# Softmax normalisation of the block-transposed attention probabilities moved from GpSimd to VectorE

A Trainium2 kernel in raw Bass, reviewed for correctness before it was run.

## The reference

~~~python
import numpy as np
import jax
import jax.numpy as jnp
def _softmax(x, axis=-1):
    return jax.nn.softmax(x, axis=axis)
def _gelu(x):
    return jax.nn.gelu(x, approximate=True)
def _silu(x):
    return jax.nn.silu(x)
def _sigmoid(x):
    return jax.nn.sigmoid(x)
def _layernorm(x, axis=-1, eps=1e-05):
    m = jnp.mean(x, axis=axis, keepdims=True)
    v = jnp.var(x, axis=axis, keepdims=True)
    return (x - m) / jnp.sqrt(v + eps)
def _scatter_add(tgt, idx, src, axis=0):
    return tgt.at[idx].add(src)
def _segment_sum(src, seg, n):
    return jax.ops.segment_sum(src, seg, n)
kernel_name = 'mk_adj_seq_d2_adj_r2_f191fb'
def setup_inputs(seed: int=0):
    np.random.seed(seed)
    _w = jnp.asarray
    def _rec_inputs():
        import jax
        import jax.numpy as jnp
        _gk = jax.random.key(seed)
        x = -0.0005207 + 1.001 * jax.random.normal(jax.random.fold_in(_gk, 1), (64, 128, 256), jnp.float32)
        _a = jax.random.bernoulli(jax.random.fold_in(_gk, 2), 0.0625, (64, 128, 128))
        _a = jnp.logical_or(_a, jnp.eye(128, dtype=bool))
        adj = _a.astype(jnp.int32)
        return (x, adj)
    x, adj = _rec_inputs()
    def _L0_gnn_setup():
        import jax, jax.numpy as jnp
        import numpy as np
        B, S, D, H = (2, 1024, 256, 8)
        HD = D // H
        EPS = 1e-05
        def _ln(x, g, b):
            mu = jnp.mean(x, axis=-1, keepdims=True)
            var = jnp.mean((x - mu) ** 2, axis=-1, keepdims=True)
            return (x - mu) * jax.lax.rsqrt(var + EPS) * g + b
        key = jax.random.key(seed)
        ks = jax.random.split(key, 16)
        x = jax.random.normal(ks[0], (B, S, D), dtype=jnp.float32)
        adj = jax.random.randint(ks[1], (B, S, S), 0, 2, dtype=jnp.int32)
        adj = adj.at[:, jnp.arange(S), jnp.arange(S)].set(1)
        edge_attr = jax.random.normal(ks[2], (B, S, S), dtype=jnp.float32)
        sc = 1.0 / np.sqrt(D)
        p = lambda k, shp: jax.random.normal(k, shp, dtype=jnp.float32) * sc
        return {'x': x, 'adj_matrix': adj, 'edge_attr_matrix': edge_attr, 'ln1_g': jnp.ones((D,)), 'ln1_b': jnp.zeros((D,)), 'ln2_g': jnp.ones((D,)), 'ln2_b': jnp.zeros((D,)), 'wq': p(ks[3], (D, D)), 'bq': jnp.zeros((D,)), 'wk': p(ks[4], (D, D)), 'bk': jnp.zeros((D,)), 'wv': p(ks[5], (D, D)), 'bv': jnp.zeros((D,)), 'wo': p(ks[6], (D, D)), 'bo': jnp.zeros((D,)), 'w1': p(ks[7], (D, 4 * D)), 'b1': jnp.zeros((4 * D,)), 'w2': p(ks[8], (4 * D, D)), 'b2': jnp.zeros((D,))}
    _L0_gnn_all = _L0_gnn_setup()
    _L0_gnn_in = {k: v for k, v in _L0_gnn_all.items() if k in ('ln1_g', 'ln1_b', 'ln2_g', 'ln2_b', 'wq', 'bq', 'wk', 'bk', 'wv', 'bv', 'wo', 'bo', 'w1', 'b1', 'w2', 'b2')}
    del _L0_gnn_all
    def _L1_gnn_setup():
        import jax, jax.numpy as jnp
        import numpy as np
        import math
        D = 256
        B, L = (8, 1024)
        EPS = 1e-05
        def layer_norm(y, gamma, beta):
            mu = jnp.mean(y, axis=-1, keepdims=True)
            var = jnp.mean(jnp.square(y - mu), axis=-1, keepdims=True)
            return (y - mu) * jax.lax.rsqrt(var + EPS) * gamma + beta
        key = jax.random.key(seed)
        ks = jax.random.split(key, 8)
        s = 1.0 / math.sqrt(D)
        x = jax.random.normal(ks[0], (B, L, D), dtype=jnp.float32)
        adj = jax.random.randint(ks[1], (B, L, L), 0, 2, dtype=jnp.int32)
        Wq = jax.random.normal(ks[2], (D, D), dtype=jnp.float32) * s
        Wk = jax.random.normal(ks[3], (D, D), dtype=jnp.float32) * s
        Wv = jax.random.normal(ks[4], (D, D), dtype=jnp.float32) * s
        Wo = jax.random.normal(ks[5], (D, D), dtype=jnp.float32) * s
        bo = jnp.zeros((D,), dtype=jnp.float32)
        gamma = jnp.ones((D,), dtype=jnp.float32)
        beta = jnp.zeros((D,), dtype=jnp.float32)
        return {'x': x, 'adj': adj, 'Wq': Wq, 'Wk': Wk, 'Wv': Wv, 'Wo': Wo, 'bo': bo, 'gamma': gamma, 'beta': beta}
    _L1_gnn_all = _L1_gnn_setup()
    _L1_gnn_in = {k: v for k, v in _L1_gnn_all.items() if k in ('Wq', 'Wk', 'Wv', 'Wo', 'bo', 'gamma', 'beta')}
    del _L1_gnn_all
    return {'x': x, 'adj': adj, 'L0_gnn_ln1_g': _L0_gnn_in['ln1_g'], 'L0_gnn_ln1_b': _L0_gnn_in['ln1_b'], 'L0_gnn_ln2_g': _L0_gnn_in['ln2_g'], 'L0_gnn_ln2_b': _L0_gnn_in['ln2_b'], 'L0_gnn_wq': _L0_gnn_in['wq'], 'L0_gnn_bq': _L0_gnn_in['bq'], 'L0_gnn_wk': _L0_gnn_in['wk'], 'L0_gnn_bk': _L0_gnn_in['bk'], 'L0_gnn_wv': _L0_gnn_in['wv'], 'L0_gnn_bv': _L0_gnn_in['bv'], 'L0_gnn_wo': _L0_gnn_in['wo'], 'L0_gnn_bo': _L0_gnn_in['bo'], 'L0_gnn_w1': _L0_gnn_in['w1'], 'L0_gnn_b1': _L0_gnn_in['b1'], 'L0_gnn_w2': _L0_gnn_in['w2'], 'L0_gnn_b2': _L0_gnn_in['b2'], 'L1_gnn_Wq': _L1_gnn_in['Wq'], 'L1_gnn_Wk': _L1_gnn_in['Wk'], 'L1_gnn_Wv': _L1_gnn_in['Wv'], 'L1_gnn_Wo': _L1_gnn_in['Wo'], 'L1_gnn_bo': _L1_gnn_in['bo'], 'L1_gnn_gamma': _L1_gnn_in['gamma'], 'L1_gnn_beta': _L1_gnn_in['beta']}
def reference(x, adj, L0_gnn_ln1_g, L0_gnn_ln1_b, L0_gnn_ln2_g, L0_gnn_ln2_b, L0_gnn_wq, L0_gnn_bq, L0_gnn_wk, L0_gnn_bk, L0_gnn_wv, L0_gnn_bv, L0_gnn_wo, L0_gnn_bo, L0_gnn_w1, L0_gnn_b1, L0_gnn_w2, L0_gnn_b2, L1_gnn_Wq, L1_gnn_Wk, L1_gnn_Wv, L1_gnn_Wo, L1_gnn_bo, L1_gnn_gamma, L1_gnn_beta):
    import jax
    import jax.numpy as jnp
    def _L0_gnn_ref(x, adj_matrix, edge_attr_matrix, ln1_g, ln1_b, ln2_g, ln2_b, wq, bq, wk, bk, wv, bv, wo, bo, w1, b1, w2, b2):
        import jax, jax.numpy as jnp
        import numpy as np
        B, S, D, H = (2, 1024, 256, 8)
        HD = D // H
        EPS = 1e-05
        def _ln(x, g, b):
            mu = jnp.mean(x, axis=-1, keepdims=True)
            var = jnp.mean((x - mu) ** 2, axis=-1, keepdims=True)
            return (x - mu) * jax.lax.rsqrt(var + EPS) * g + b
        b, s, d = x.shape
        residual = x
        nx = _ln(x, ln1_g, ln1_b)
        q = (nx @ wq + bq).reshape(b, s, H, HD).transpose(0, 2, 1, 3)
        k = (nx @ wk + bk).reshape(b, s, H, HD).transpose(0, 2, 1, 3)
        v = (nx @ wv + bv).reshape(b, s, H, HD).transpose(0, 2, 1, 3)
        adjf = adj_matrix.astype(jnp.float32)
        bias = jnp.where(adj_matrix > 0, 0.1 * edge_attr_matrix * adjf, -jnp.inf)[:, None]
        scores = jnp.einsum('bhqd,bhkd->bhqk', q, k) / np.sqrt(HD) + bias
        attn = jax.nn.softmax(scores, axis=-1)
        out = jnp.einsum('bhqk,bhkd->bhqd', attn, v)
        out = out.transpose(0, 2, 1, 3).reshape(b, s, d)
        x1 = residual + (out @ wo + bo)
        n2 = _ln(x1, ln2_g, ln2_b)
        mlp = jax.nn.gelu(n2 @ w1 + b1, approximate=False) @ w2 + b2
        return x1 + mlp
    def _L1_gnn_ref(x, adj, Wq, Wk, Wv, Wo, bo, gamma, beta):
        import jax, jax.numpy as jnp
        import numpy as np
        import math
        D = 256
        B, L = (8, 1024)
        EPS = 1e-05
        def layer_norm(y, gamma, beta):
            mu = jnp.mean(y, axis=-1, keepdims=True)
            var = jnp.mean(jnp.square(y - mu), axis=-1, keepdims=True)
            return (y - mu) * jax.lax.rsqrt(var + EPS) * gamma + beta
        d_out = Wq.shape[1]
        scale = 1.0 / math.sqrt(d_out)
        Q = x @ Wq
        K = x @ Wk
        V = x @ Wv
        sc = jnp.einsum('bld,bmd->blm', Q, K) * scale
        mask = adj == 0
        sc = jnp.where(mask, -jnp.inf, sc)
        all_inf = jnp.all(mask, axis=-1, keepdims=True)
        sc = jnp.where(all_inf, 0.0, sc)
        w = jax.nn.softmax(sc, axis=-1)
        out = jnp.einsum('blm,bmd->bld', w, V)
        y = x + out @ Wo + bo
        return layer_norm(y, gamma, beta)
    x = _L0_gnn_ref(x, adj, adj, L0_gnn_ln1_g, L0_gnn_ln1_b, L0_gnn_ln2_g, L0_gnn_ln2_b, L0_gnn_wq, L0_gnn_bq, L0_gnn_wk, L0_gnn_bk, L0_gnn_wv, L0_gnn_bv, L0_gnn_wo, L0_gnn_bo, L0_gnn_w1, L0_gnn_b1, L0_gnn_w2, L0_gnn_b2)
    x = _L1_gnn_ref(x, adj, L1_gnn_Wq, L1_gnn_Wk, L1_gnn_Wv, L1_gnn_Wo, L1_gnn_bo, L1_gnn_gamma, L1_gnn_beta)
    return x
_drawn_inputs = setup_inputs
def setup_inputs(seed=0):
    import zlib
    import numpy as np
    out = dict(_drawn_inputs(seed))
    spreads = {'L0_gnn_ln1_g': (1.0, 0.2),
     'L0_gnn_ln1_b': (0.0, 0.1),
     'L0_gnn_ln2_g': (1.0, 0.2),
     'L0_gnn_ln2_b': (0.0, 0.1),
     'L0_gnn_bq': (0.0, 0.1),
     'L0_gnn_bk': (0.0, 0.1),
     'L0_gnn_bv': (0.0, 0.1),
     'L0_gnn_bo': (0.0, 0.1),
     'L0_gnn_b1': (0.0, 0.1),
     'L0_gnn_b2': (0.0, 0.1),
     'L1_gnn_bo': (0.0, 0.1),
     'L1_gnn_gamma': (1.0, 0.2),
     'L1_gnn_beta': (0.0, 0.1)}
    factors = {}
    for name, (base, spread) in spreads.items():
        noise = np.random.default_rng([zlib.crc32(name.encode()), seed]).standard_normal(out[name].shape)
        drawn = base * np.exp(spread * noise) if base else spread * noise
        out[name] = jnp.asarray(drawn.astype(out[name].dtype))
    for name, factor in factors.items():
        out[name] = (out[name] * factor).astype(out[name].dtype)
    return out
~~~

## The kernel before

This version passed the check below.

Parts that the change does not touch are left out, as marked.

~~~python
import concourse.bass as bass
from concourse import mybir
from contextlib import ExitStack
GRAPHS, NODES, D = 64, 128, 256
HEADS = 8
HD = D // HEADS
HIDDEN = 4 * D
PER = 4
GROUPS = GRAPHS // PER + 1
TOK = PER * NODES
KT = D // 128
HT = HIDDEN // 128
HPT = 128 // HD
WARM = 10
EPS = 1e-5
SCALE0 = 1.0 / float(HD) ** 0.5
SCALE1 = 1.0 / float(D) ** 0.5
MASKED = -1.0e30
SPLIT = {n: i + 1 for i, n in enumerate(("wk", "wq", "wv", "w1", "w2", "qk1", "vo1"))}
UP_PARTS = ((0, 4), (4, 6), (6, 8))
ALL = slice(None)
def size(g):
# ... lines 23 to 35 left out
def toks(g):
    return slice(0, NODES * size(g))
def of_pair(q):
    return slice(2 * q, 2 * q + 2)
def build(nc, x, adj, ln1_g, ln1_b, ln2_g, ln2_b, wq, bq, wk, bk, wv, bv, wo, bo, w1, b1, w2, b2,
          wq1, wk1, wv1, wo1, bo1, gamma, beta, out):
    f32, f32r, i32 = mybir.dt.float32, mybir.dt.float32r, mybir.dt.int32
    ALU, ACT = mybir.AluOpType, mybir.ActivationFunctionType
# ... lines 44 to 49 left out
    with ExitStack() as ctx:
        def sb(name, shape, dt=f32):
            return ctx.enter_context(nc.sbuf_tensor(name, shape, dt))
        def sem(name):
            return ctx.enter_context(nc.semaphore(name))
# ... lines 55 to 64 left out
        COLS = sum(k for _, _, k in vectors)
# ... lines 66 to 74 left out
        xs = sb("xs", [128, PER, D])
        adj_i = sb("adj_i", [128, PER, NODES], i32)
        pen0 = adj_i[:, :, :].bitcast(f32)
        adj_g = sb("adj_g", [128, PER, NODES])
        adj_f = sb("adj_f", [128, PER, NODES])
        adj_s = sb("adj_s", [128, PER, NODES])
        bias0 = sb("bias0", [128, PER, NODES])
        pen1 = sb("pen1", [128, PER, NODES])
        x_bo = sb("x_bo", [128, PER, D])
        nx = sb("nx", [128, PER, D])
# ... lines 85 to 87 left out
        v = sb("v", [128, PER, HEADS, HD])
        p_s = sb("p_s", [128, HPT, 4, NODES])
        neg_max = sb("neg_max", [128, HPT, 4])
        psum = sb("psum", [128, HPT, 4])
        rsum = sb("rsum", [128, HPT, 4])
        pT = sb("pT", [128, HPT, 4, NODES])
        avT = parts("avT", [128, 4, NODES])
        x1 = sb("x1", [128, PER, D])
        x1_b2 = sb("x1_b2", [128, PER, D])
# ... lines 97 to 102 left out
        vo = sb("vo", [128, PER, D])
        p1 = sb("p1", [128, PER, NODES])
        p1T = sb("p1T", [128, PER, NODES])
        neg_max1 = sb("neg_max1", [128, PER])
        sum1 = sb("sum1", [128, PER])
# ... lines 108 to 111 left out
        usual = {"x2": x2, "y": y, "x2T_f": x2T_f, "x2T": x2T, "tT": tT, "vo": vo, "p1": p1, "p1T": p1T}
        pT_of = (pT, p_s)
        parked = nc.dram_tensor("parked", (2, HPT, NODES // 32, 32, NODES // 32, NODES), f32).ap()
        def by_blocks(g):
            return not (isinstance(g, int) and g < 2)
        def pT_part(g, q, r, place):
            t = pT_of[q]
            return t[:, r, :, 32 * place:32 * place + 32] if by_blocks(g) else t[:, r, place, :]
        def blocks_done(g, q, r):
            return 4 * (pair0(g) - pair0(2) + q) + r + 1
        avT_of = ([a[:, :, :] for a in avT], [h[:, 0, :].rearrange("p (h n) -> p h n", h=4) for h in n2T])
# ... lines 123 to 128 left out
        raw = {"wk": x1[:, 0:KT, :], "wq": x1[:, KT:2 * KT, :], "wv": square(pen1[:, :, :]),
               "wq1": x2[:, 0:KT, :], "wk1": x2[:, KT:2 * KT, :],
               "wv1": square(p1[:, :, :]), "wo1": square(p1T[:, :, :])}
        raw["wo"] = kT[:, :, 2 * NODES:]
        w1_raw = (flat(x2T_f[:, :, :]), flat(tT[:, :, :]))
        w2_raw = (y[:, :, :], vo[:, :, :])
        l1_T = {"wq1": x1_b2[:, 0:KT, :], "wk1": x1_b2[:, KT:2 * KT, :], "wv1": x2[:, KT:2 * KT, :]}
        bv_cols = x1[:, KT, :].rearrange("p (t n) -> p t n", t=KT)
        lns = {n: dict(stats=sb(f"stats{n}", [128, PER, 6]), mv=sb(f"mv{n}", [128, PER, 2]),
                       ve=sb(f"ve{n}", [128, PER]), rstd=sb(f"rstd{n}", [128, PER])) for n in (1, 2, 3, 4)}
        def ln_of(n, g):
            return lns[4 if n == 3 and is_last(g) else n]
        bank = [ctx.enter_context(nc.psum_tensor(f"bank{i}", [128, 512], f32)) for i in range(8)]
        up_bank = (4, 5, 6, 7)
        usual_banks = dict(nx=(0, 1), k=(2, 3), q=(0, 1), v=(6, 7), av=(6, 7), wo=(6, 7), up=up_bank, down=(4, 5),
                           n2=(4, 5), x2=(4, 5), t=(4, 5), s1=5, vo=(6, 7), p1=6, av1=(6, 7))
        own_banks = dict(nx=(0, 1), k=(2, 3), q=(0, 1), v=(6,), av=(0,), wo=(1,), up=(0, 1, 2, 3), down=(0, 1),
                         n2=(2, 3), x2=(2, 3), t=(4, 5), s1=1, vo=(0,), p1=3, av1=(2, 1))
        first_banks = (dict(nx=(6, 7), k=(5, 6), q=(5, 4), v=(6,), av=(0,), wo=(1,), n2=(4, 5), down=(6,), x2=(7, 4),
                            t=(7, 4), s1=5, vo=(6,), p1=7, av1=(6,)),
                       dict(nx=(4, 7), k=(5, 6), q=(5, 4), v=(6, 4), av=(0, 2), wo=(1, 3)),
                       dict(nx=(7, 5), k=(5, 6), q=(5, 6)))
        l1_bank, l1_mm_bank = (4, 6, 5), (7, 4)
        def at(n, g):
            if isinstance(g, int) and g < len(first_banks):
                return first_banks[g].get(n, usual_banks[n])
            return (own_banks if is_last(g) else usual_banks)[n]
        def av1_place(g, b):
            if is_last(g):
                return bank[at("av1", g)[b]][:, 0:D]
            return bank[at("av1", g)[b // 2]][:, D * (b % 2):D * (b % 2) + D]
        up_shift_bank = (6, 7, 7)
        def hidden(g, i):
            return (0, 2, 1, 3, 4, 6, 5, 7)[i] if isinstance(g, int) and g == 0 else i
        def up_place(g, j):
            if isinstance(g, int) and g == 0:
                return bank[up_bank[j // 2]][:, D * (j % 2):D * (j % 2) + D]
            return bank[at("up", g)[j % 4]][:, toks(g)]
        w_load = {n: sem(f"{n}_load") for n in ("wk", "wq", "wv", "wo", "w1", "w2", "l1")}
        vec_load, row_load, bo_load = sem("vec_load"), sem("row_load"), sem("bo_load")
        x0_load, x_load = sem("x0_load"), sem("x_load")
        adj_load = sem("adj_load")
        out_store = sem("out_store")
        dve_half, pool_ident = sem("dve_half"), sem("pool_ident")
        pe_cols, dve_cols = sem("pe_cols"), sem("dve_cols")
        act_hi, dve_lo = sem("act_hi"), sem("dve_lo")
        pe_shift, dve_shift = sem("pe_shift"), sem("dve_shift")
        pe_l1, pe_l1_mm = sem("pe_l1"), sem("pe_l1_mm")
        dve_l1, act_l1 = sem("dve_l1"), sem("act_l1")
        stand_dve, stand_pool = sem("stand_dve"), sem("stand_pool")
        pe_nxT = sem("pe_nxT")
        pe_k, pe_q, pe_v = sem("pe_k"), sem("pe_q"), sem("pe_v")
        pe_s, pe_pT, pe_av, pe_wo = sem("pe_s"), sem("pe_pT"), sem("pe_av"), sem("pe_wo")
        pe_n2T = sem("pe_n2T")
        pe_up, pe_down = sem("pe_up"), sem("pe_down")
        pe_x2T = sem("pe_x2T")
        pe_t, pe_vo = sem("pe_t"), sem("pe_vo")
        pe_s1, pe_p1T, pe_av1 = sem("pe_s1"), sem("pe_p1T"), sem("pe_av1")
        act_nxT = sem("act_nxT")
        act_k, act_q, act_v = sem("act_k"), sem("act_q"), sem("act_v")
        act_p, act_pT = sem("act_p"), sem("act_pT")
        act_attn, act_wo, dve_wo = sem("act_attn"), sem("act_wo"), sem("dve_wo")
        act_n2T = sem("act_n2T")
        act_h, act_h_hi = sem("act_h"), sem("act_h_hi")
        act_x2T, act_x2T_hi = sem("act_x2T"), sem("act_x2T_hi")
        act_t, act_vo = sem("act_t"), sem("act_vo")
        act_p1, act_p1T = sem("act_p1"), sem("act_p1T")
        ln_dve = {n: sem(f"ln{n}_dve") for n in (1, 2, 3)}
        dve_nxT = sem("dve_nxT")
        dve_s, dve_r, dve_p = sem("dve_s"), sem("dve_r"), sem("dve_p")
        pool_p = sem("pool_p")
        dve_blocks = sem("dve_blocks")
        park_store, park_load = [sem(f"park_store{q}") for q in range(2)], [sem(f"park_load{q}") for q in range(2)]
        dve_pT, dve_attn, dve_x1 = sem("dve_pT"), sem("dve_attn"), sem("dve_x1")
        dve_n2T = sem("dve_n2T")
        dve_h = sem("dve_h")
        dve_x2 = sem("dve_x2")
        dve_x2T = sem("dve_x2T")
        dve_t, dve_vo = sem("dve_t"), sem("dve_vo")
        dve_s1, dve_r1 = sem("dve_s1"), sem("dve_r1")
        dve_y = sem("dve_y")
        dve_out = sem("dve_out")
        end_dve, end_pool = sem("end_dve"), sem("end_pool")
        ln_pool = {n: sem(f"ln{n}_pool") for n in (1, 2, 3)}
        pool_adj, pool_pen0, pool_edge = sem("pool_adj"), sem("pool_pen0"), sem("pool_edge")
        pool_bias = sem("pool_bias")
        pool_pen1, pool_adj_f = sem("pool_pen1"), sem("pool_adj_f")
        pool_xbo, pool_x1b, pool_x2b = sem("pool_xbo"), sem("pool_x1b"), sem("pool_x2b")
        pool_out = sem("pool_out")
        row_loads = [(rows["b2"], b2), (rows["bo1"], bo1), (rows["gamma"], gamma),
                     (rows["beta"], beta)]
        VECS_ALL, ROWS_ALL, L1_ALL = 16 * len(vectors), 16 * len(row_loads), 16 * 4
        END = ((GROUPS - 2, 0), (GROUPS - 2, 1), (GROUPS - 1, 0))
        block = ctx.enter_context(nc.Block())
        @block.sync
        def _(sp):
            def load_x(g):
                if not (isinstance(g, int) and g <= 1):
                    sp.wait_ge(ln_dve[1], ln0(g))
                    sp.wait_ge(pool_xbo, g)
                sp.dma_start(xs[:, 0:size(g), :], group_of(x, "n d", g)).then_inc(x_load, 16)
            def load_adj(g):
                sp.wait_ge(pool_bias, g)
                sp.dma_start(adj_i[:, 0:size(g), :], group_of(adj, "n k", g)).then_inc(adj_load, 16)
            def load_weight(n, dst, src):
                sp.dma_start(dst, src.rearrange("(t p) n -> p t n", p=128)).then_inc(w_load[n], 16)
            def store(g):
                sp.wait_ge(pool_out, 2 * g + 2)
                sp.dma_start(group_of(out, "n d", g), y[:, 0:size(g), :]).then_inc(out_store, 16)
            def store_blocks(g, q):
                sp.wait_ge(dve_blocks, blocks_done(g, q, HPT - 1))
                for a in range(NODES // 32):
                    sp.dma_start(parked[q].rearrange("r b j a x -> j (r b) a x")[:, :, a, :],
                                 pT[32 * a:32 * a + 32, :, :, :].rearrange("p r b x -> p (r b) x")).then_inc(park_store[q], 16)
            def load_blocks(g, q):
                for u in pairs(g):
                    sp.wait_ge(park_store[u], 64 * g - 64)
                sp.dma_start(pT_of[q][:, :, :, :].rearrange("p r a x -> p r (a x)"),
                             parked[q].rearrange("r b j a x -> (b j) r (a x)")).then_inc(park_load[q], 16)
            def load_row(dst, src, signal):
                sp.dma_start(dst[:, :], src.rearrange("(a d) -> a d", a=1).to_broadcast([128, D])).then_inc(signal, 16)
            sp.dma_start(x_bo[:, 0:2, :], group_of(x, "n d", 0)).then_inc(x0_load, 16)
            load_weight("wk", raw["wk"], wk)
            for n, src, k in vectors[4:]:
                sp.dma_start(vec_rows[first_col[n]:first_col[n] + k, :], src.rearrange("(t p) -> t p", p=128)).then_inc(vec_load, 16)
            for n, src in (("wq", wq), ("wv", wv)):
                load_weight(n, raw[n], src)
            load_adj(0)
            load_x(1)
            load_weight("wo", raw["wo"], wo)
            load_row(rows["bo"], bo, bo_load)
            for t in range(KT):
                sp.dma_start(w1_raw[t], w1[128 * t:128 * t + 128]).then_inc(w_load["w1"], 16)
# ... lines 262 to 301 left out
        def _(pe):
# ... lines 303 to 444 left out
            def p_transpose(g, q):
                for r in range(HPT):
                    pe.wait_ge(dve_p, 4 * (pair0(g) + q) + r + 1)
                    for place in range(4):
                        last = tr(bank[r][:, nodes(place)], p_s[:, r, place, :], ident[:, :])
                    last.then_inc(pe_pT, 1)
            def attend(g, q):
# ... lines 452 to 774 left out
        def _(act):
# ... lines 776 to 778 left out
            def identity(dst, src, **kw):
                return run(dst, src, ACT.Identity, **kw)
            def high(n, w, gain=None):
                act.wait_ge(w_load[n], 16)
                for t in range(KT):
# ... lines 784 to 822 left out
            def exps(g, q, r):
                act.wait_ge(dve_s, 4 * (pair0(g) + q) + r + 1)
                if by_blocks(g):
                    if q == 1:
                        act.wait_ge(dve_blocks, blocks_done(g, 0, r))
                    elif r == 0:
                        act.wait_ge(pe_av, pair0(g))
                for place in range(4):
                    scored, part = bank[r][:, NODES * place:NODES * place + NODES], p_s[:, r, place, :]
                    to, of = (part, scored) if by_blocks(g) else (scored, part)
                    last = run(to, of, ACT.Exp, scale=-1.0,
# ... lines 834 to 1068 left out
        def _(dve):
            V = nc.vector
            V.memset(minus_half[:, :], -0.5).then_inc(dve_half, 1)
            def low(dst, src, hi, gain=None):
                if gain is None:
                    return V.tensor_tensor(dst, src, hi.bitcast(f32), ALU.subtract)
                return V.scalar_tensor_tensor(out=dst, in0=src, scalar=gain, in1=hi.bitcast(f32),
                                              op0=ALU.mult, op1=ALU.subtract)
            def shifts_kq():
                dve.wait_ge(pe_shift, 1)
                V.tensor_tensor(cols["bk"], bank[2][:, 0:KT], cols["bk"], ALU.add).then_inc(dve_shift, 1)
                V.tensor_tensor(cols["bq"], bank[2][:, KT:2 * KT], cols["bq"], ALU.add).then_inc(dve_shift, 1)
                dve.wait_ge(dve_shift, 3)
                V.tensor_scalar(cols["bq"], cols["bq"], SCALE0, None, ALU.mult).then_inc(dve_shift, 1)
            def shift_v():
                dve.wait_ge(pe_shift, 2)
                V.tensor_tensor(cols["bv"], bank[5][:, 0:KT], cols["bv"], ALU.add).then_inc(dve_shift, 1)
                dve.wait_ge(dve_shift, 5)
                dve.wait_ge(dve_lo, SPLIT["wq"])
                V.tensor_copy(bv_cols, cols["bv"][:, :, None].to_broadcast([128, KT, 128])).then_inc(dve_shift, 1)
            def shift_bo():
                dve.wait_ge(pe_shift, 3)
# ... lines 1091 to 1115 left out
            def l1_low(k, n, w, scale):
                dve.wait_ge(act_hi, SPLIT[n])
                low(w[1][:, :, :], bank[l1_mm_bank[k]][:, :].rearrange("p (m d) -> p m d", m=KT), w[0][:, :, :],
                    scale).then_inc(dve_lo, 1)
            def sums(n, g, src, graphs):
                for b in graphs:
                    V.bn_stats(ln_of(n, g)["stats"][:, b, :], src[:, b, :]).then_inc(ln_dve[n], 1)
            def moments(n, g):
                t, s, k = ln_of(n, g), ln_dve[n], size(g)
                dve.wait_ge(s, ln0(g) + k)
                dve.sem_inc(stand_dve, 1)
                for b in range(k):
                    V.bn_aggr(t["mv"][:, b, :], t["stats"][:, b, :]).then_inc(s, 1)
                dve.wait_ge(s, ln0(g) + 2 * k)
                dve.wait_ge(ln_pool[n], g)
                V.tensor_scalar(t["ve"][:, 0:k], t["mv"][:, 0:k, 1], EPS, None, ALU.add).then_inc(s, 1)
            def normed(n, g, src, dst):
                t, s = ln_of(n, g), ln_dve[n]
                dve.wait_ge(ln_pool[n], g + 1)
                dve.sem_inc(stand_dve, 1)
                for b in range(size(g)):
                    V.tensor_scalar(dst[:, b, :], src[:, b, :], t["mv"][:, b, 0:1], t["rstd"][:, b:b + 1],
                                    ALU.subtract, ALU.mult).then_inc(s, 1)
            def x_of(g):
                return x_bo if isinstance(g, int) and g == 0 else xs
            def sums1(g):
                if isinstance(g, int) and g == 0:
                    dve.wait_ge(x0_load, 16)
                else:
                    dve.wait_ge(x_load, 16 * g)
                sums(1, g, x_of(g), range(size(g)))
            def norm1(g):
                if not (isinstance(g, int) and g < 2):
                    dve.wait_ge(pe_n2T, 2 * g - 2)
                normed(1, g, x_of(g), nx)
            def nxT_low(g):
                for t in range(KT):
                    dve.wait_ge(act_nxT, 2 * g + t + 1)
                    low(nxT[1][:, t, toks(g)], bank[at("nx", g)[t]][:, toks(g)], nxT[0][:, t, toks(g)]).then_inc(dve_nxT, 1)
            def biased(g, q, r):
                dve.wait_ge(pe_s, pair0(g) + q + 1)
                if q == 0 and r == 0:
                    dve.wait_ge(pool_bias, g + 1)
                    if not by_blocks(g):
                        dve.wait_ge(pe_av, pair0(g))
                dve.sem_inc(stand_dve, 1)
                for place in range(4):
                    scored = bank[r][:, NODES * place:NODES * place + NODES]
                    last = V.tensor_tensor_reduce(
                        scored if by_blocks(g) else p_s[:, r, place, :], scored,
                        bias0[:, 2 * q + place // 2, :], -1.0, -3.0 * MASKED, ALU.add, ALU.min, neg_max[:, r, place:place + 1])
                last.then_inc(dve_s, 1)
            def inverse(g, q, r):
                dve.wait_ge(act_p, 4 * (pair0(g) + q) + r + 1)
                V.reciprocal(rsum[:, r, :], psum[:, r, :]).then_inc(dve_r, 1)
            def divided(g, q, r):
                count = 4 * (pair0(g) + q) + r + 1
                inverse(g, q, r)
                dve.wait_ge(dve_r, count)
                V.tensor_tensor(p_s[:, r, :, :], bank[r][:, :].rearrange("p (h n) -> p h n", h=4),
                                rsum[:, r, :, None].to_broadcast([128, 4, NODES]), ALU.mult).then_inc(dve_p, 1)
            def blocks(g, q, r):
                dve.wait_ge(pool_p, blocks_done(g, q, r))
                if r == 0:
                    if q == 0:
                        dve.wait_ge(pe_av, pair0(g) - 1)
                    else:
                        dve.wait_ge(park_store[0], 64 * g - 64)
                V.transpose(pT[:, r, :, :].rearrange("p b (l i) -> p l b i", l=4),
                            p_s[:, r, :, :].rearrange("p l (b j) -> p l b j", j=32)).then_inc(dve_blocks, 1)
            def pT_copy(g, q, r):
                dve.wait_ge(pe_pT, 4 * (pair0(g) + q) + r + 1)
                V.tensor_copy(pT_of[q][:, r, :, :], bank[r][:, :].rearrange("p (h n) -> p h n", h=4)).then_inc(dve_pT, 1)
            def low_wo():
                dve.wait_ge(act_wo, 1)
                low(wo_p[1][:, :, :], raw["wo"], wo_p[0][:, :, :]).then_inc(dve_wo, 1)
            def attn_low(g, q):
                dve.wait_ge(act_attn, pair0(g) + q + 1)
                low(avT_of[q][1], bank[at("av", g)[q]][:, :].rearrange("p (h n) -> p h n", h=4),
                    avT_of[q][0]).then_inc(dve_attn, 1)
            def residual1(g, q, B):
                dve.wait_ge(pe_wo, pair0(g) + q + 1)
                if q == 0:
                    dve.wait_ge(pool_xbo, g + 1)
                    if B:
                        dve.wait_ge(pool_x1b, g)
                V.tensor_tensor(x1[:, of_pair(q), :], bank[at("wo", g)[q]][:, :].rearrange("p (b d) -> p b d", b=2),
                                x_bo[:, of_pair(q), :], ALU.add).then_inc(dve_x1, 1)
            def sums2(g, q):
                dve.wait_ge(dve_x1, pair0(g) + q + 1)
                dve.sem_inc(stand_dve, 1)
                sums(2, g, x1, (2 * q, 2 * q + 1))
            def norm2(g):
                normed(2, g, x1, nx)
            def n2T_low(g):
                for t in range(KT):
                    dve.wait_ge(act_n2T, 2 * g + t + 1)
                    low(n2T[1][:, t, toks(g)], bank[at("n2", g)[t]][:, toks(g)], n2T[0][:, t, toks(g)]).then_inc(dve_n2T, 1)
            def h_low(g, i):
                j = hidden(g, i)
                dve.wait_ge(act_h_hi, HT * g + i + 1)
                low(hT[1][:, j, toks(g)], up_place(g, j), hT[0][:, j, toks(g)]).then_inc(dve_h, 1)
            def last_residual2(g, b):
                dve.wait_ge(pe_down, pair0(g) + b + 1)
                if b == 0:
                    dve.wait_ge(pool_x1b, g + 1)
                V.tensor_tensor(home("x2", g)[:, b, :], bank[at("down", g)[b]][:, 0:D], x1_b2[:, b, :], ALU.add).then_inc(dve_x2, 1)
            def residual2(g, q):
                dve.wait_ge(pe_down, pair0(g) + q + 1)
                if q == 0:
                    dve.wait_ge(pool_x1b, g + 1)
                    dve.wait_ge(dve_y, graph0(g))
                V.tensor_tensor(home("x2", g)[:, of_pair(q), :], bank[at("down", g)[q]][:, :].rearrange("p (b d) -> p b d", b=2),
                                x1_b2[:, of_pair(q), :], ALU.add).then_inc(dve_x2, 1)
            def x2T_low(g):
                for t in range(KT):
                    dve.wait_ge(act_x2T_hi, 2 * g + t + 1)
                    x_p = home("x2T", g)
                    low(x_p[1][:, t, toks(g)], bank[at("x2", g)[t]][:, toks(g)], x_p[0][:, t, toks(g)]).then_inc(dve_x2T, 1)
            def t_copy(g):
                dve.wait_ge(pe_t, 2 * g + 2)
                V.tensor_copy(home("tT", g)[:, 1, toks(g)], bank[at("t", g)[1]][:, toks(g)]).then_inc(dve_t, 1)
            def biased1(g):
                dve.wait_ge(pe_s1, g + 1)
                dve.wait_ge(pool_pen1, g + 1)
                dve.sem_inc(stand_dve, 1)
                for b in range(size(g)):
                    last = V.tensor_tensor_reduce(home("p1", g)[:, b, :], bank[at("s1", g)][:, NODES * b:NODES * b + NODES],
                                                  pen1[:, b, :], -1.0, -3.0 * MASKED, ALU.add, ALU.min, neg_max1[:, b:b + 1])
                last.then_inc(dve_s1, 1)
# ... lines 1246 to 1251 left out
            def residual3(g, q):
# ... lines 1253 to 1259 left out
                for b in (2 * q, 2 * q + 1):
                    if is_last(g):
                        dve.wait_ge(pe_av1, pair0(g) + b + 1)
                    V.scalar_tensor_tensor(out=home("y", g)[:, b, :], in0=av1_place(g, b),
                                           scalar=rsum1[:, b:b + 1], in1=home("x2", g)[:, b, :],
                                           op0=ALU.mult, op1=ALU.add).then_inc(dve_y, 1)
            def sums3(g):
                dve.wait_ge(dve_y, graph0(g) + size(g))
# ... lines 1268 to 1277 left out
            def end_moments(u):
# ... lines 1279 to 1285 left out
                dve.wait_ge(end_dve, 7 * u + 4)
                V.tensor_scalar(t["ve"][:, of_pair(q)], t["mv"][:, of_pair(q), 1], EPS, None, ALU.add).then_inc(end_dve, 1)
            def end_gained(u):
                g, q = END[u]
                o, t = home("y", g), ln_of(3, g)
                dve.wait_ge(row_load, ROWS_ALL)
                for b in (2 * q, 2 * q + 1):
                    V.scalar_tensor_tensor(out=o[:, b, :], in0=o[:, b, :], scalar=t["mv"][:, b, 0:1], in1=rows["gamma"][:, :],
                                           op0=ALU.subtract, op1=ALU.mult).then_inc(end_dve, 1)
            def end_shifted(u):
                g, q = END[u]
# ... lines 1297 to 1299 left out
                for b in (2 * q, 2 * q + 1):
                    V.scalar_tensor_tensor(out=o[:, b, :], in0=o[:, b, :], scalar=t["rstd"][:, b:b + 1], in1=rows["beta"][:, :],
                                           op0=ALU.mult, op1=ALU.add).then_inc(dve_out, 1)
            def turn(gp, ga, gb, gc):
                whole = size(gp) > 2
# ... lines 1305 to 1527 left out
            dve.wait_ge(dve_cols, 1)
            V.tensor_scalar(ln1_gs[:, :], cols["ln1_g"], SCALE0, None, ALU.mult).then_inc(dve_shift, 1)
            norm1(0)
            low_weight("wk", wk_p, cols["ln1_g"])
# ... lines 1532 to 1575 left out
        def _(pool):
            P = nc.gpsimd
# ... lines 1578 to 1581 left out
            def row_of(n, k):
                return rows[n][:, None, :].to_broadcast([128, k, D])
            def rstd(n, g):
                k = size(g)
# ... lines 1586 to 1593 left out
            def adjacency(g):
# ... lines 1595 to 1597 left out
                pool.sem_inc(stand_pool, 1)
                P.tensor_copy(adj_g[:, 0:k, :], adj_i[:, 0:k, :]).then_inc(pool_adj, 1)
                pool.wait_ge(pool_adj, g + 1)
                pool.sem_inc(stand_pool, 1)
                P.tensor_scalar(pen0[:, 0:k, :], adj_g[:, 0:k, :], 0.0, MASKED, ALU.is_le, ALU.mult).then_inc(pool_pen0, 1)
            def edges(g):
                k = size(g)
                pool.wait_ge(pool_adj, g + 1)
                pool.wait_ge(pool_bias, g)
                pool.sem_inc(stand_pool, 1)
                P.tensor_scalar(adj_s[:, 0:k, :], adj_g[:, 0:k, :], 0.1, None, ALU.mult).then_inc(pool_edge, 1)
                pool.wait_ge(pool_edge, 2 * g + 1)
                P.tensor_tensor(adj_s[:, 0:k, :], adj_s[:, 0:k, :], adj_g[:, 0:k, :], ALU.mult).then_inc(pool_edge, 1)
            def bias(g):
                k = size(g)
                pool.wait_ge(dve_s, 4 * pair0(g))
                pool.wait_ge(pool_pen0, g + 1)
                pool.wait_ge(pool_edge, 2 * g + 2)
                P.tensor_tensor(bias0[:, 0:k, :], adj_s[:, 0:k, :], pen0[:, 0:k, :], ALU.add).then_inc(pool_bias, 1)
            def mask1(g):
                k = size(g)
                pool.wait_ge(dve_s1, g)
                pool.wait_ge(pool_adj_f, g + 1)
                pool.sem_inc(stand_pool, 1)
                P.tensor_scalar(pen1[:, 0:k, :], adj_f[:, 0:k, :], 0.0, MASKED, ALU.is_equal, ALU.mult).then_inc(pool_pen1, 1)
            def move_up(g):
                k = size(g)
                pool.wait_ge(pool_adj, g + 1)
                pool.wait_ge(pool_pen1, g)
                pool.sem_inc(stand_pool, 1)
                P.tensor_copy(adj_f[:, 0:k, :], adj_g[:, 0:k, :]).then_inc(pool_adj_f, 1)
            def first_x_plus_bo():
                pool.wait_ge(ln_dve[1], ln_end(0))
                pool.wait_ge(dve_shift, 7)
                P.tensor_tensor(x_bo[:, 0:2, :], x_bo[:, 0:2, :], row_of("bo", 2), ALU.add).then_inc(pool_xbo, 1)
            def x_plus_bo(g):
                k = size(g)
                pool.wait_ge(x_load, 16 * g)
                pool.wait_ge(dve_x1, pair0(g))
                P.tensor_tensor(x_bo[:, 0:k, :], xs[:, 0:k, :], row_of("bo", k), ALU.add).then_inc(pool_xbo, 1)
            def x1_plus_b2(g):
                k = size(g)
                pool.wait_ge(dve_x1, pair0(g) + k // 2)
                if isinstance(g, int) and g == 0:
                    pool.wait_ge(row_load, ROWS_ALL)
                    pool.wait_ge(pe_l1_mm, 1)
                else:
                    pool.wait_ge(dve_x2, pair0(g))
                P.tensor_tensor(x1_b2[:, 0:k, :], x1[:, 0:k, :], row_of("b2", k), ALU.add).then_inc(pool_x1b, 1)
            def x2_plus_bo(g):
                k = size(g)
                pool.wait_ge(pe_x2T, 2 * g + 2)
                x = home("x2", g)
                P.tensor_tensor(x[:, 0:k, :], x[:, 0:k, :], row_of("bo1", k), ALU.add).then_inc(pool_x2b, 1)
            def gain(g, graphs):
                pool.wait_ge(ln_dve[3], ln_end(g) - size(g) + graphs)
                o = home("y", g)
                P.tensor_tensor(o[:, 0:graphs, :], o[:, 0:graphs, :], row_of("gamma", graphs), ALU.mult).then_inc(pool_out, 1)
            def offset(g, graphs):
                pool.wait_ge(pool_out, 2 * g + 1)
                o = home("y", g)
                P.tensor_tensor(o[:, 0:graphs, :], o[:, 0:graphs, :], row_of("beta", graphs), ALU.add).then_inc(pool_out, 1)
            def normal(g, q, r):
                pool.wait_ge(dve_r, 4 * (pair0(g) + q) + r + 1)
                P.tensor_tensor(p_s[:, r, :, :], p_s[:, r, :, :], rsum[:, r, :, None].to_broadcast([128, 4, NODES]),
                                ALU.mult).then_inc(pool_p, 1)
            def first_turn():
                rstd(1, 2)
                pool.wait_ge(ln_dve[1], ln_end(2))
                adjacency(2)
                edges(2)
                bias(2)
                x2_plus_bo(0)
                rstd(2, 1)
                pool.wait_ge(ln_dve[2], ln_end(1))
                x_plus_bo(2)
                x1_plus_b2(1)
                mask1(1)
                move_up(2)
                for r in range(HPT):
                    normal(2, 0, r)
            def second_turn():
                rstd(1, 3)
                pool.wait_ge(ln_dve[1], ln_end(3))
                adjacency(3)
                edges(3)
                rstd(3, 0)
                gain(0, 2)
                offset(0, 2)
                bias(3)
                for r in range(HPT):
                    normal(2, 1, r)
                x2_plus_bo(1)
                for r in range(HPT):
                    normal(3, 0, r)
                rstd(2, 2)
                pool.wait_ge(ln_dve[2], ln_end(2))
                x_plus_bo(3)
                x1_plus_b2(2)
                mask1(2)
                move_up(3)
                for r in range(HPT):
                    normal(3, 1, r)
            def turn(gp, ga, gb, gc):
                rstd(1, gp)
                pool.wait_ge(ln_dve[1], ln_end(gp))
                adjacency(gp)
                edges(gp)
                bias(gp)
                rstd(3, gc)
                gain(gc, size(gc))
                offset(gc, size(gc))
                for r in range(HPT):
                    normal(gp, 0, r)
                x2_plus_bo(gb)
                if size(gp) > 2:
                    for r in range(3):
                        normal(gp, 1, r)
                rstd(2, ga)
                pool.wait_ge(ln_dve[2], ln_end(ga))
                if size(gp) > 2:
                    normal(gp, 1, 3)
                x_plus_bo(gp)
                x1_plus_b2(ga)
                mask1(ga)
                move_up(gp)
            def last_turn(ga, gb, gc):
                rstd(3, gc)
                pool.wait_ge(ln_dve[3], ln_end(gc))
                gain(gc, size(gc))
                offset(gc, size(gc))
                rstd(2, ga)
                pool.wait_ge(ln_dve[2], ln_end(ga))
                x1_plus_b2(ga)
                x2_plus_bo(gb)
                mask1(ga)
                x2_plus_bo(ga)
                for u in range(len(END)):
                    end_rstd(u)
            rstd(1, 0)
            adjacency(0)
            edges(0)
            bias(0)
            move_up(0)
            rstd(1, 1)
            pool.wait_ge(ln_dve[1], ln_end(1))
            first_x_plus_bo()
            adjacency(1)
            edges(1)
            bias(1)
            rstd(2, 0)
            pool.wait_ge(ln_dve[2], ln_end(0))
            x_plus_bo(1)
            mask1(0)
            move_up(1)
            x1_plus_b2(0)
            first_turn()
            second_turn()
            with pool.Fori(3, GROUPS - 2) as g:
                turn(g + 1, g, g - 1, g - 2)
            turn(GROUPS - 1, GROUPS - 2, GROUPS - 3, GROUPS - 4)
            last_turn(GROUPS - 1, GROUPS - 2, GROUPS - 3)
_INS = ['x', 'adj', 'L0_gnn_ln1_g', 'L0_gnn_ln1_b', 'L0_gnn_ln2_g', 'L0_gnn_ln2_b', 'L0_gnn_wq', 'L0_gnn_bq',
        'L0_gnn_wk', 'L0_gnn_bk', 'L0_gnn_wv', 'L0_gnn_bv', 'L0_gnn_wo', 'L0_gnn_bo', 'L0_gnn_w1', 'L0_gnn_b1',
        'L0_gnn_w2', 'L0_gnn_b2', 'L1_gnn_Wq', 'L1_gnn_Wk', 'L1_gnn_Wv', 'L1_gnn_Wo', 'L1_gnn_bo',
        'L1_gnn_gamma', 'L1_gnn_beta']
def kernel(**inputs):
    import numpy as _np
    import concourse.bacc as _bacc
    from concourse import mybir as _mybir
    from concourse.bass_utils import run_bass_kernel_spmd as _run
    nc = _bacc.Bacc("TRN2", target_bir_lowering=False, num_devices=1)
    arrays, args = {}, []
    for name in _INS:
        a = _np.ascontiguousarray(inputs[name])
        arrays[f"in_{name}"] = a
        args.append(nc.dram_tensor(f"in_{name}", a.shape, _mybir.dt.from_np(a.dtype), kind="ExternalInput").ap())
    args.append(nc.dram_tensor("out_0", (GRAPHS, NODES, D), _mybir.dt.float32, kind="ExternalOutput").ap())
    build(nc, *args)
    r = _run(nc, [arrays], core_ids=[0])
    return r.results[0]["out_0"]
~~~

## The change

For groups 2 and up, the layer-0 probabilities are scaled by the reciprocal row sums before the 32x32 block transpose. That multiply ran on GpSimd as `normal`, with a `pool_p` handshake back to VectorE. The change issues it on VectorE inside `blocks`, between the reciprocal and the transpose, and reuses `dve_p` as its completion semaphore. GpSimd is left with the adjacency, bias, residual and layer-norm work, and one cross-engine round trip per (g, q, r) disappears.

~~~diff
--- before.py
+++ after.py
@@ -195,9 +195,8 @@
         act_p1, act_p1T = sem("act_p1"), sem("act_p1T")
         ln_dve = {n: sem(f"ln{n}_dve") for n in (1, 2, 3)}
         dve_nxT = sem("dve_nxT")
         dve_s, dve_r, dve_p = sem("dve_s"), sem("dve_r"), sem("dve_p")
-        pool_p = sem("pool_p")
         dve_blocks = sem("dve_blocks")
         park_store, park_load = [sem(f"park_store{q}") for q in range(2)], [sem(f"park_load{q}") for q in range(2)]
         dve_pT, dve_attn, dve_x1 = sem("dve_pT"), sem("dve_attn"), sem("dve_x1")
         dve_n2T = sem("dve_n2T")
@@ -1174,9 +1173,12 @@
                 dve.wait_ge(dve_r, count)
                 V.tensor_tensor(p_s[:, r, :, :], bank[r][:, :].rearrange("p (h n) -> p h n", h=4),
                                 rsum[:, r, :, None].to_broadcast([128, 4, NODES]), ALU.mult).then_inc(dve_p, 1)
             def blocks(g, q, r):
-                dve.wait_ge(pool_p, blocks_done(g, q, r))
+                dve.wait_ge(dve_r, 4 * (pair0(g) + q) + r + 1)
+                V.tensor_tensor(p_s[:, r, :, :], p_s[:, r, :, :], rsum[:, r, :, None].to_broadcast([128, 4, NODES]),
+                                ALU.mult).then_inc(dve_p, 1)
+                dve.wait_ge(dve_p, 4 * (pair0(g) + q) + r + 1)
                 if r == 0:
                     if q == 0:
                         dve.wait_ge(pe_av, pair0(g) - 1)
                     else:
@@ -1656,12 +1658,8 @@
             def offset(g, graphs):
                 pool.wait_ge(pool_out, 2 * g + 1)
                 o = home("y", g)
                 P.tensor_tensor(o[:, 0:graphs, :], o[:, 0:graphs, :], row_of("beta", graphs), ALU.add).then_inc(pool_out, 1)
-            def normal(g, q, r):
-                pool.wait_ge(dve_r, 4 * (pair0(g) + q) + r + 1)
-                P.tensor_tensor(p_s[:, r, :, :], p_s[:, r, :, :], rsum[:, r, :, None].to_broadcast([128, 4, NODES]),
-                                ALU.mult).then_inc(pool_p, 1)
             def first_turn():
                 rstd(1, 2)
                 pool.wait_ge(ln_dve[1], ln_end(2))
                 adjacency(2)
@@ -1673,10 +1671,8 @@
                 x_plus_bo(2)
                 x1_plus_b2(1)
                 mask1(1)
                 move_up(2)
-                for r in range(HPT):
-                    normal(2, 0, r)
             def second_turn():
                 rstd(1, 3)
                 pool.wait_ge(ln_dve[1], ln_end(3))
                 adjacency(3)
@@ -1684,21 +1680,15 @@
                 rstd(3, 0)
                 gain(0, 2)
                 offset(0, 2)
                 bias(3)
-                for r in range(HPT):
-                    normal(2, 1, r)
                 x2_plus_bo(1)
-                for r in range(HPT):
-                    normal(3, 0, r)
                 rstd(2, 2)
                 pool.wait_ge(ln_dve[2], ln_end(2))
                 x_plus_bo(3)
                 x1_plus_b2(2)
                 mask1(2)
                 move_up(3)
-                for r in range(HPT):
-                    normal(3, 1, r)
             def turn(gp, ga, gb, gc):
                 rstd(1, gp)
                 pool.wait_ge(ln_dve[1], ln_end(gp))
                 adjacency(gp)
@@ -1706,18 +1696,11 @@
                 bias(gp)
                 rstd(3, gc)
                 gain(gc, size(gc))
                 offset(gc, size(gc))
-                for r in range(HPT):
-                    normal(gp, 0, r)
                 x2_plus_bo(gb)
-                if size(gp) > 2:
-                    for r in range(3):
-                        normal(gp, 1, r)
                 rstd(2, ga)
                 pool.wait_ge(ln_dve[2], ln_end(ga))
-                if size(gp) > 2:
-                    normal(gp, 1, 3)
                 x_plus_bo(gp)
                 x1_plus_b2(ga)
                 mask1(ga)
                 move_up(gp)
~~~

## The check

The check is the build for the chip, then a run in the instruction-level simulator with its race detector on. The run must end, and the outputs must be finite and agree with the reference within bounds. The ways it can end:

A. it passes
B. a data race: two accesses to the same memory (SBUF, PSUM or DRAM) that nothing orders, a PSUM bank conflict among them
C. a semaphore race: a wait that different increments can meet, or an increment or clear that is not ordered with a wait and can change what the wait sees
D. deadlock or hang: instructions wait on each other for ever, whether the build finds the cycle, the simulator stops, or the run times out
E. NaN or inf turns up in an output or on the way
F. wrong values: finite, but they differ from the reference by more than the check allows
G. a read of memory that was never written or still holds another tile's data, or an access out of bounds
H. the build refuses the kernel: no space, an operand or instruction that the hardware rules do not allow, or a check of the builder such as low-precision accumulation
I. the chip stops the program with an error

## The review, before the run

**Count of `dve_p`.** This semaphore now has two sources, so its base value matters most. `divided` increments it once per (q, r) for groups 0 and 1, which hold 1 and 2 pairs. That gives 4 + 8 = 12 increments, and 4*pair0(2) = 12. The first `blocks(2, 0, 0)` therefore makes increment 13 and waits for 4*(3+0)+0+1 = 13. From there one increment per `blocks` call matches the formula up to 4*32 = 128 at the last group. `dve_r` already follows the same series, because `inverse` runs once per (g, q, r) on both paths.

**Two sources, one order.** Both kinds of increment come from VectorE in program order. `exps(2, 0, 0)` waits `pe_av >= pair0(2)`, so every `divided(1, ...)` has finished before group 2 has probabilities. PE's `p_transpose` waits at most for 12, and the new increments start only after PE has passed that point. No wait can be met by the wrong increment.

**Self-wait on `dve_r`.** `blocks` now waits for its own engine's reciprocal, so `inverse(g, q, r)` must be issued earlier in the VectorE stream. The `turn` body is not shown. The old chain `dve_r` -> `normal` -> `pool_p` -> `blocks` already needed that order, or the earlier version would have hung. No new cross-engine wait is added, and GpSimd only loses waits.

**`p_s`.** ACT writes it in `exps`. The reciprocal waits `act_p`, and the multiply waits `dve_r`, so the multiply follows the exponentials transitively. The transpose reads after `dve.wait_ge(dve_p, ...)`, which covers the same-engine read after write. ACT refills `p_s[:, r]` for q=1 only after `dve_blocks`, hence after both multiply and transpose. For q=1 the DMA refill in `load_blocks` waits `park_store`, which follows `dve_blocks`. The next group's `exps` waits `pe_av`.

**`rsum` and `psum`.** `inverse(g, 1, r)` overwrites `rsum[:, r]`, but needs `act_p` from an `exps` that waited `dve_blocks(g, 0, r)`. The next group is held by `pe_av`. No reader is left on GpSimd.

**`pT`.** The `pe_av` and `park_store[0]` waits at r == 0 still stand directly before the transpose. Moving the multiply ahead of them is harmless, because it touches only `p_s` and `rsum`.

**Orderings that `normal` supplied indirectly.** This deserves the least trust: GpSimd may now run further ahead, and VectorE no longer observes it through `pool_p`. The visible pairs each have their own wait:
- `bias` overwrites `bias0` after `dve_s >= 4*pair0(g)`, and `biased` waits `pool_bias`.
- `mask1` overwrites `pen1` after `dve_s1 >= g`, and `biased1` waits `pool_pen1`.
- `x_plus_bo` waits `dve_x1`, and `residual1` waits `pool_xbo`.
- `x1_plus_b2` waits `dve_x1` and `dve_x2`. `residual1` waits `pool_x1b` under `B`, and that value is zero for group 0.
- `x2_plus_bo` waits `pe_x2T`, `gain` waits `ln_dve[3]`, and `offset` waits `pool_out`.
- `moments` and `normed` wait `ln_pool`.

Waits inside the omitted `residual3`, `adjacency` and `rstd` bodies cannot be read. `move_up` and the next `adjacency` have no `normal` between them in the steady loop, so that pair did not rest on the removed code there.

**Leftover names.** Every visible use of `pool_p` and `normal` is gone: the declaration, the old `blocks` wait, the definition of `normal` with its increment of `pool_p`, and the calls in `first_turn`, `second_turn` and `turn`. A use in an omitted line would stop the build, but only `blocks` had reason to wait on it.

**Operand rules and numerics.** The new `tensor_tensor` has the in-place elementwise form that GpSimd ran. The zero-stride `rsum` broadcast already runs on VectorE in `divided`. Both SBUF inputs start at partition 0, so the Trainium skill's VectorE page on inputs starting in different quadrants does not apply. The arithmetic is the same fp32 multiply of written data.

Chances: A 90%, B 3%, C 1%, D 2%, E 0.5%, F 1%, G 0.5%, H 1.5%, I 0.5%.

Forecast: A.

## The result

The version passed the check. It also gave the right result on a Trainium2 chip.

## Which parts matter

Each of these was run through the same check:

- the change without its part at lines 199 to 199 (from `pool_p = sem("pool_p")`) of the kernel before: passed the check

## Why

The version passed the check and gave the right result on the chip. No earlier failing try is shown, so the account below rests on the printed lines.

**The shared counter.** `dve_p` now counts both `divided` and `blocks`. The groups hold 2, fifteen times 4, and 2 graphs, so pair0(1) = 1 and pair0(2) = 3. Groups 0 and 1 give 4 * 3 = 12 increments through `divided`. The first multiply in `blocks(2, 0, 0)` is increment 13, and `dve.wait_ge(dve_p, 4 * (pair0(g) + q) + r + 1)` asks for 4 * 3 + 1 = 13. Each later call adds one to both sides, up to 128.

A small slip would be to keep the old wait value. `blocks_done(2, 0, 0)` is 1, which the first 12 increments already satisfy, so the transpose would not wait for its multiply at all (not run).

**Multiply, then transpose, on one engine.** The transpose reads the `p_s[:, r, :, :]` that the multiply has just written. The new `dve_p` wait orders the two. The Trainium skill, in its VectorE page, states that the pipeline drain between Vector instructions does not make a read after a write safe on the same engine, so program order alone would not do. Leaving the wait out would risk a race or stale probabilities (not run).

**Reciprocal, then multiply.** `dve.wait_ge(dve_r, 4 * (pair0(g) + q) + r + 1)` stands before the multiply. The reciprocal in `inverse` waits `act_p` on the same engine, so the exponentials in `p_s` are complete too. If `blocks` stood ahead of its `inverse` in the VectorE stream, the engine would wait for itself. The caller is left out, but the earlier chain through `normal` needed the same order.

**Reuse of `p_s`, `psum` and `rsum`.** For q = 1, `act.wait_ge(dve_blocks, blocks_done(g, 0, r))` holds ACT until the transpose of q = 0 is done. That transpose follows the multiply, the last reader of `rsum[:, r, :]`. The second reciprocal waits `act_p`, so it stands behind the same chain. For the next group ACT waits `pe_av`. `load_blocks` refills `p_s` only after `park_store`, whose stores wait `dve_blocks`.

**Removing the GpSimd side.** The old wait on `pool_p` and its only visible producer, `normal`, went together. Removing `normal` while leaving `dve.wait_ge(pool_p, ...)` would leave a wait that nothing printed could meet (not run). GpSimd may now run further ahead. The visible writers have their own waits: `bias` on `dve_s`, `mask1` on `dve_s1`, `x_plus_bo` on `dve_x1`, `gain` on `ln_dve[3]`.

**The run with a part left out.** With `pool_p = sem("pool_p")` kept, the check still passed. The unused declaration does no harm, and its removal is cleanup. That run says nothing about the other parts.

The evidence does not settle how each wait fares alone, since none was removed by itself. The omitted bodies of `adjacency`, `rstd` and `residual3` and the VectorE `turn` cannot be argued from the printed text.

## On a chip

The run on a Trainium2 chip gave the right result, which answers, for that run, whether the simulator's pass carries over to the chip. What remains is timing on other runs: the skill's VectorE page reports stale reads between consecutive Vector instructions without a semaphore, and here the `dve_r` and `dve_p` waits in `blocks` cover both such pairs.

## The review in hindsight

The forecast was right. The deciding step was working out the base of the shared semaphore: "The first `blocks(2, 0, 0)` therefore makes increment 13 and waits for 4*(3+0)+0+1 = 13." That closes the most likely fault in merging two sources onto one counter, a wait value that earlier increments already meet.

The second useful step was asking what GpSimd's removed instruction had ordered indirectly. The review listed most of the visible GpSimd writers with their own waits (`edges` is not in the list), and named the omitted bodies as unreadable. It also closed the `rsum` reuse by following `act_p` back through `dve_blocks`.

One remark is narrower than it reads. "`move_up` and the next `adjacency` have no `normal` between them in the steady loop" is true of `turn`, but the start-up code did have `normal` calls there: after `move_up(2)` in `first_turn` and after `move_up(3)` in `second_turn`. The review limited its claim with the words "there" and "in the steady loop" and did not take up those two places. The pass shows that nothing the check detects depended on them.

## What to carry to other kernels

When an instruction moves to another engine and its completion signal joins an existing semaphore, count the increments already made before the first new wait, and check that the wait value starts above them. Keep a semaphore wait or an explicit drain between two dependent instructions that now share VectorE, because the skill's VectorE page says the pipeline drain between Vector instructions is not a data fence. Then list what the old handshake ordered by the way, and find each remaining pair's own wait.
